# A change to a kernel

A Trainium2 kernel in raw Bass. Each change is traced through the code before it is run; then its result is given, and at the end why.

## The inputs

From the reference program:

~~~python
kernel_name = 'mk_xattn_ffn_d2_seqx_r4_6bf1f6'
~~~

The reference program's inputs, by name, type and shape:

~~~text
x: float32 [16, 128, 512]
ctx_2048: float32 [16, 128, 512]
L0_xattn_Wi: float32 [1536, 16]
L0_xattn_bi: float32 [16]
L0_xattn_Wf: float32 [1536, 16]
L0_xattn_bf: float32 [16]
L0_xattn_ln_scale: float32 [512]
L0_ffn_rms_weight: float32 [512]
L0_ffn_router_w: float32 [512, 8]
L0_ffn_w_gate: float32 [8, 512, 256]
L0_ffn_w_up: float32 [8, 512, 256]
L0_ffn_w_down: float32 [8, 256, 512]
L0_ffn_sw_gate: float32 [512, 256]
L0_ffn_sw_up: float32 [512, 256]
L0_ffn_sw_down: float32 [256, 512]
L1_xattn_q_w: float32 [512, 2048]
L1_xattn_q_b: float32 [2048]
L1_xattn_k_w: float32 [512, 2048]
L1_xattn_k_b: float32 [2048]
L1_xattn_v_w: float32 [512, 2048]
L1_xattn_v_b: float32 [2048]
L1_xattn_ki_w: float32 [512, 2048]
L1_xattn_ki_b: float32 [2048]
L1_xattn_vi_w: float32 [512, 2048]
L1_xattn_vi_b: float32 [2048]
L1_xattn_o_w: float32 [2048, 512]
L1_xattn_o_b: float32 [512]
L1_xattn_nq_s: float32 [2048]
L1_xattn_nkt_s: float32 [2048]
L1_xattn_nki_s: float32 [2048]
L1_ffn_weight: float32 [512, 512]
L1_ffn_bias: float32 [512]
~~~

## The kernel

This version passes the check below. Parts that the changes do not touch are left out, as marked.

~~~python
from contextlib import ExitStack
import numpy as np
import concourse.bass as bass
from concourse import mybir
F32 = mybir.dt.float32
F32R = mybir.dt.float32r
BF16 = mybir.dt.bfloat16
U32 = mybir.dt.uint32
ALU = mybir.AluOpType
ACT = mybir.ActivationFunctionType
AX = mybir.AxisListType.X
P = 128
B, S, D = 16, 128, 512
# ... lines 14 to 16 left out
G = B // GB
# ... lines 18 to 22 left out
H1, DH1 = 16, 128
INNER = H1 * DH1
# ... lines 25 to 38 left out
        self.eng, self.sem, self.base, self.done, self.i, self.per = eng, sem, 0, 0, 0, 0
# ... lines 40 to 48 left out
class Phase:
# ... lines 50 to 66 left out
    def sem(self, name):
        self.sems.append(self.nc.alloc_semaphore(name=f"{self.name}_{name}"))
        return self.sems[-1]
    def hold(self, eng, sem):
        eng.sem_inc(sem, 1)
# ... lines 72 to 79 left out
class RowStats:
# ... lines 81 to 96 left out
    def root(self, act):
        act.wait_ge(self.aggregated, 1)
        self.nc.scalar.activation(self.K.rstd[:], self.K.mv[:, :, 1], ACT.Sqrt, bias=self.K.eps5[:, 0:1]
# ... lines 100 to 118 left out
def values_and_gates(nc, K, M, A, E1, x_split, lead, trail, a, v_dram, tail_dram, split_dram, xn_dram, ct_dram, g_dram):
    with Phase(nc, "values") as ph:
        sb, sem = ph.sb, ph.sem
        QUADS = H1 // 4
        FOURS = [(q, g) for q in range(QUADS) for g in range(G) if (q, g) not in DEFERRED + [TAIL] + LAST_LATE]
        OF = [(q, g * GB + b) for q, g in FOURS for b in range(GB)]
        UNITS = len(OF)
        OPENS = [OF.index((q, 0)) for q in range(QUADS)] + [UNITS]
# ... lines 127 to 129 left out
        GATES = [18 + (UNITS - 13 - 18) // 3 * g for g in range(G)]
# ... lines 131 to 133 left out
        raw = A.gmax[:, 2:4, :].rearrange("p k n -> p (k n)").rearrange("p (c n) -> p c n", c=C)
# ... lines 135 to 137 left out
        out = [sb("out", [P, 4, GB, DH1]), A.out]
# ... lines 139 to 143 left out
        bias = sb("bias", [64, 1])
# ... lines 145 to 158 left out
        turned, lead_done, trail_done, plain_done = sem("turned"), sem("lead_done"), sem("trail_done"), sem("plain_done")
        wl_done, wt_done = sem("wl_done"), sem("wt_done")
        product, even_done, odd_done = sem("product"), sem("even_done"), sem("odd_done")
# ... lines 162 to 172 left out
        ps = K.ps
# ... lines 174 to 176 left out
        def _(sp):
# ... lines 178 to 201 left out
            sp.dma_start(bias[0:H0, :], a["L0_xattn_bi"].rearrange("(h a) -> h a", a=1)).then_inc(gates_loaded, 16)
            sp.dma_start(bias[32:32 + H0, :], a["L0_xattn_bf"].rearrange("(h a) -> h a", a=1)).then_inc(gates_loaded, 16)
# ... lines 204 to 212 left out
            for u in range(UNITS):
# ... lines 214 to 220 left out
                if u % 4 == 2 and u >= 6 and u < 6 + 4 * G:
                    g = (u - 6) // 4
                    sp.wait_ge(trail_done, (g + 1) * C)
# ... lines 224 to 267 left out
        def _(pool):
            own = Own(pool, own_pool)
            nc.gpsimd.memset(w_gate[:], 0.0)
            nc.gpsimd.memset(bias[:], 0.0).then_inc(cleared, 1)
# ... lines 272 to 275 left out
            for q in range(1, QUADS):
                pool.wait_ge(raw_loaded, 16 * q)
                if q > 1:
                    pool.wait_ge(product, OPENS[q - 1])
# ... lines 280 to 291 left out
        def _(act):
# ... lines 293 to 296 left out
            def turn_plain(t):
# ... lines 298 to 300 left out
                act.wait_ge(trail_done, t + 1)
# ... lines 302 to 311 left out
            for u in range(UNITS):
                if u + C < G * C:
                    turn_lead(u + C)
                if u % 2 == 0:
                    room(act, u)
                    act.wait_ge(product, u + 1)
# ... lines 318 to 327 left out
                for g in range(G):
# ... lines 329 to 340 left out
                    if at == 5:
# ... lines 342 to 355 left out
                        nc.scalar.activation(fa, fa, ACT.Ln, bias=1.0).then_inc(sp_done, 1)
# ... lines 357 to 367 left out
        def _(dve):
            own = Own(dve, own_dve)
            def turn_trail(t):
                g, c = divmod(t, C)
                dve.wait_ge(lead_done, t + 1)
                nc.vector.tensor_tensor(trail[:, c, g * N:(g + 1) * N], ps[:, bank(t), :],
                                        lead[:, c, g * N:(g + 1) * N].bitcast(F32), ALU.subtract).then_inc(trail_done, 1)
# ... lines 375 to 392 left out
            def open_gates(g):
# ... lines 394 to 396 left out
                nc.vector.scalar_tensor_tensor(irow[:], ps[0:32, 6, :], bias[0:32, :], part[0:32, :], ALU.add, ALU.add)
                nc.vector.scalar_tensor_tensor(part[32:64, :], ps[32:64, 6, :], bias[32:64, :], part[32:64, :], ALU.add,
# ... lines 399 to 420 left out
            for u in range(UNITS):
                if u + C < G * C:
                    turn_trail(u + C)
                if u % 2 == 1:
                    room(dve, u)
                    dve.wait_ge(product, u + 1)
# ... lines 427 to 460 left out
        def _(pe):
            def turn(t):
# ... lines 463 to 465 left out
                if t >= C:
                    last = t - C if t < C + 2 else t - 2
                    pe.wait_ge(trail_done, last + 1)
# ... lines 469 to 473 left out
            def unit(u):
# ... lines 475 to 477 left out
                if q == 0 and b % GB == 0:
                    pe.wait_ge(trail_done, (b // GB + 1) * C)
# ... lines 480 to 485 left out
                ins.then_inc(product, 1)
            def turn_x(g, c):
# ... lines 488 to 493 left out
                else:
                    pe.wait_ge(trail_done, G * C)
# ... lines 496 to 530 left out
            for u in range(UNITS):
# ... lines 532 to 547 left out
        ins = three_passes(nc, ps[:, TAIL_BANKS[b], :], split[:, 1, 0, c, rows], split[:, 1, 1, c, rows], tail_w[:, 0, c],
                           tail_w[:, 1, c], c == 0, c == C - 1)
    return ins
def heads_and_keys(nc, K, M, A, E1, tail_dram, tail_w, tail_v, ctx_dram, ln_scale, xn_dram, ct_dram, g_dram, split_dram, w_dram, b_dram, k_dram, rk):
    PER = H0
# ... lines 553 to 557 left out
    UNITS = PER * G
    with Phase(nc, "heads") as ph:
        sb, sem = ph.sb, ph.sem
# ... lines 561 to 570 left out
        raw = sb("raw", [P, 2, C, 2 * P])
# ... lines 572 to 589 left out
        product, key_done, ksq_done, total_blank, total_done = (
            sem("product"), sem("key_done"), sem("ksq_done"), sem("total_blank"), sem("total_done"))
# ... lines 592 to 594 left out
        def after(g, n):
            if n < PER:
                return g, n
            return ((g + 1) % G if isinstance(g, int) else within(nc, (g + 1) & (G - 1), G - 1)), n - PER
        def half(g):
            return g % 2 if isinstance(g, int) else within(nc, g & 1, 1)
        def raw_heads(g):
            return hraw[:, bass.ds(half(g), 1)].rearrange("p a b h e -> p (a b h) e")
        def lagging(g, n, step):
            q, m = divmod(n, PER)
            if not isinstance(g, int) or 0 <= (g + q) * PER + m < UNITS:
# ... lines 606 to 614 left out
        def from_unit(g, m, least):
            return not isinstance(g, int) or unit_number(g, m) >= least
# ... lines 617 to 620 left out
        EARLY = (G - 1) * GB
        block = ph.block()
        ps = K.ps
        @block.sync
        def _(sp):
# ... lines 626 to 654 left out
            def body(g, first, last=False):
                for n in range(PER):
# ... lines 657 to 677 left out
                    if n == LAG:
                        if not first:
                            sp.wait_ge(product, g * PER)
# ... lines 681 to 685 left out
                    if n == LAG and last:
# ... lines 687 to 691 left out
                        sp.dma_start(E1.wcol[:], E1.rms.rearrange("(c p) -> p c", p=P), allow_slow_non_contiguous=True
                                     ).then_inc(E1.small_loaded, 16)
                        sp.dma_start(E1.rw[:], E1.router.rearrange("(c p) e -> p c e", p=P)).then_inc(E1.small_loaded, 16)
# ... lines 695 to 701 left out
            for m in range(PER - LAG + 1, PER):
                if unit_number(G - 1, m) + 3 < UNITS:
# ... lines 704 to 706 left out
            sp.wait_ge(masked, UNITS + AHEAD)
            sp.wait_ge(dec_done, UNITS + 2)
# ... lines 709 to 717 left out
            sp.wait_ge(E1.small_loaded, 32)
            for k in range(2):
                sp.wait_ge(raw_loaded[k], 16 * (UNITS // 4))
# ... lines 721 to 726 left out
        def _(pool):
            pool.sem_inc(norm_done, FIRST)
            pool.sem_inc(res_done, FIRST)
# ... lines 730 to 738 left out
            def value(g, count, b):
                if b == 0:
                    pool.wait_ge(loaded_ctx, (count + 1) * GB * 16)
                    if not isinstance(g, int) or g > 1:
# ... lines 743 to 802 left out
            pool.wait_ge(product, (G - 1) * PER)
# ... lines 804 to 817 left out
        def _(act):
            nc.scalar.activation(K.scrap[:], K.ones[:, 0:1], ACT.Exp)
            def exp(g, n, first):
# ... lines 821 to 825 left out
                for b in range(GB):
                    ins = nc.scalar.activation(dec[:, n % 2, b], gmax[:, h // 2 % 4, h % 2 * N + b * S:h % 2 * N + (b + 1) * S],
                                               ACT.Exp, scale=-1.0,
                                               bias=M.nat[:, 0, bass.ds(g1, 1), b, h:h + 1].rearrange("p a h -> p (a h)"))
                ins.then_inc(dec_done, 1)
            def pair(g, k):
                act.wait_ge(pv, g * PER + 2 * k + 2)
                if k == 0 and not (isinstance(g, int) and g == 0):
# ... lines 834 to 849 left out
            def deviation(g):
                act.wait_ge(var_done, g + 1)
                nc.scalar.activation(small[:, 4], small[:, 3], ACT.Sqrt, bias=K.eps6[:, 0:1]).then_inc(std_done, 1)
            def weight_lead(g, m):
                act.wait_ge(raw_loaded[m // 2 % 2], (g * (PER // 4) + m // 4 + 1) * 16)
                if from_unit(g, m, 2):
                    act.wait_ge(product, unit_number(g, m) - 1)
# ... lines 857 to 859 left out
            def keep_key(g, m):
                u = unit_number(g, m)
                if isinstance(g, int) and u == 0:
                    act.wait_ge(kbias_loaded, 16)
                act.wait_ge(product, u + 1)
# ... lines 865 to 867 left out
                nc.scalar.activation(key[:, m % 2, :], ps[:, 6 + m % 2, :], ACT.Identity, bias=kbias[:, m:m + 1]
# ... lines 869 to 872 left out
                nc.scalar.activation(ksq[:, m % 2, :], ps[:, 6 + m % 2, :], ACT.Square, bias=kbias[:, m:m + 1]
# ... lines 874 to 902 left out
            for m in range(PER - LAG, PER + 1):
# ... lines 904 to 909 left out
                if m == PER - LAG + 6:
                    deviation(last)
                    act.wait_ge(early_agg, 1)
                    nc.scalar.activation(K.rstd[:, 0:EARLY], K.mv[:, 0:EARLY, 1], ACT.Sqrt, bias=K.eps5[:, 0:1]
                                         ).then_inc(early_root, 1)
                if m == PER:
                    act.wait_ge(early_ms, 1)
                    nc.scalar.activation(msq[:], msq[:], ACT.Sqrt, bias=K.eps6[:, 0:1]).then_inc(early_rms, 1)
            def keep_tail(b):
                act.wait_ge(tail_product, b + 1)
                if b == 0:
                    act.wait_ge(wt_done, UNITS)
# ... lines 922 to 925 left out
            nc.scalar.activation(rk[:], ps[:, 2, 0:B], ACT.Sqrt, scale=1.0 / INNER, bias=K.eps6[:, 0:1]).then_inc(rk_done, 1)
            keep_tail(1)
            act.wait_ge(late_agg, 1)
            nc.scalar.activation(K.rstd[:, EARLY:], K.mv[:, EARLY:, 1], ACT.Sqrt, bias=K.eps5[:, 0:1]).then_inc(late_root, 1)
# ... lines 930 to 933 left out
            for k in range(2):
                act.wait_ge(key_stored[k], 16 * (UNITS // 2))
# ... lines 936 to 1061 left out
        def _(pe):
# ... lines 1063 to 1086 left out
            def keys(g, m):
                u = unit_number(g, m)
                if m == 0:
                    pe.wait_ge(split_loaded, (g + 1) * 2 * C * 16)
                pe.wait_ge(wt_done, u + 1)
                if from_unit(g, m, 2):
                    pe.wait_ge(ksq_done, u - 1)
                part = lambda k, c: split[:, bass.ds(half(g), 1), k, c, :].rearrange("p a n -> p (a n)")
                for c in range(C):
                    ins = three_passes(nc, ps[:, 6 + m % 2, :], wl[:, m % 2, c, :], wt[:, m % 2, c, :], part(0, c),
                                       part(1, c), c == 0, c == C - 1)
                ins.then_inc(product, 1)
            def body(g, first):
                for n in range(PER):
                    keys_at(g, n, 0, keys, first)
# ... lines 1102 to 1108 left out
            for m in range(PER - LAG, PER):
                keys(G - 1, m)
# ... lines 1111 to 1113 left out
            pe.wait_ge(total_done, UNITS)
# ... lines 1115 to 1120 left out
def mlstm(nc, K, E1, x_split, a, tail_dram, tail_w, tail_v, v_dram, split_dram, ct_dram, k_dram, rk):
    xn_dram = nc.dram_tensor("xn_turned", [C, P, T], F32).ap()
    g_dram = nc.dram_tensor("running_max", [H0 * T], F32).ap()
    with Phase(nc, "mlstm") as ph:
        M, A = Gates(), Ahead()
        M.nat = ph.sb("nat", [P, 2, G, GB, H0])
        A.ctx, A.kT = ph.sb("ctx", [P, GB, D]), ph.sb("kT", [P, C, N])
        A.q, A.gmax = ph.sb("q", [P, 2, N]), ph.sb("gmax", [P, 4, 2 * N])
        A.out = E1.raw[:, 0:4 * GB * DH1].rearrange("p (k b d) -> p k b d", k=4, b=GB)
        A.v_stored = ph.sem("v_stored")
        A.loaded_ctx = ph.sem("loaded_ctx")
        A.g_ring = [ph.sem(f"g_ring{k}") for k in range(4)]
        A.q_ring = [ph.sem(f"q_ring{k}") for k in range(2)]
        A.kT_ring = [ph.sem(f"kT_ring{c}") for c in range(C)]
# ... lines 1135 to 1140 left out
    sb, sem = ph.sb, ph.sem
# ... lines 1142 to 1146 left out
    both = sb("both", [P, B, E])
# ... lines 1148 to 1150 left out
    before = sb("before", [P, P])
# ... lines 1152 to 1185 left out
        own = Own(dve, own_dve)
# ... lines 1187 to 1246 left out
def first_ffn_operands(outer, inner, a):
    E1 = FirstFfn()
    E1.raw, E1.raw_loaded = outer.sb("raw", [P, SHARED]), outer.sem("raw_loaded")
# ... lines 1250 to 1254 left out
    E1.loaded, E1.small_loaded = inner.sem("loaded"), inner.sem("small_loaded")
# ... lines 1256 to 1258 left out
def turned_and_shared(nc, K, R, E1, tail_w, tail_v, v_dram, lead, trail, normal, logits, rows_dram, gate_up_dram, rk, rk_dram):
    UP, DOWN = C * F, 2 * C * F
    GU = C * 2 * F
    EARLY = (G - 1) * GB
    with Phase(nc, "shared") as ph:
        sb, sem = ph.sb, ph.sem
# ... lines 1265 to 1279 left out
        staged, turned, lead_done, trail_done = sem("staged"), sem("turned"), sem("lead_done"), sem("trail_done")
# ... lines 1281 to 1285 left out
        ps = K.ps
# ... lines 1287 to 1320 left out
        def _(act):
            act.wait_ge(ms_done, 1)
            nc.scalar.activation(square[:], square[:], ACT.Sqrt, bias=K.eps6[:, 0:1]).then_inc(rms_done, 1)
            act.wait_ge(E1.small_loaded, 32)
            nc.scalar.activation(rw[:, :, 0, :], E1.rw[:], ACT.Copy).then_inc(rw_lead, 1)
            def turned_rows(g, at):
                for c in chunks(g)[at]:
                    bank = ps[:, 4 * (g % 2) + c, :]
                    act.wait_ge(turned, through(g, c))
                    nc.scalar.activation(lead[:, c, g * N:(g + 1) * N], bank, ACT.Identity, scale=E1.wcol[:, c:c + 1]
# ... lines 1331 to 1334 left out
            def keep_logits(g):
                act.wait_ge(tail_stored, 16)
                act.wait_ge(upright, g + 1)
                nc.scalar.activation(logits[:, g * GB:(g + 1) * GB, :],
                                     logit_bank(g)[:, 0:GB * E].rearrange("p (b e) -> p b e", b=GB),
                                     ACT.Identity).then_inc(logit_done, 1)
# ... lines 1341 to 1357 left out
        def _(dve):
            own = Own(dve, own_late)
            late = slice(EARLY, B)
            own(nc.vector.reciprocal(K.rstd[:, late], K.rstd[:, late]))
            own(nc.vector.tensor_tensor(square[:], K.mv[:, late, 1], K.rstd[:, late], ALU.mult))
            nc.vector.tensor_tensor(square[:], square[:], K.rstd[:, late], ALU.mult).then_inc(ms_done, 1)
# ... lines 1364 to 1373 left out
            own(nc.vector.tensor_tensor(E1.scale[:, late], K.rstd[:, late], square[:], ALU.mult))
            stage_rows(1)
            nc.vector.tensor_tensor(fold[:], K.ident[0:2 * E, 0:E], K.ident[0:2 * E, E:2 * E], ALU.add).then_inc(fold_done, 1)
            dve.wait_ge(E1.small_loaded, 32)
            dve.wait_ge(rw_lead, 1)
            nc.vector.tensor_tensor(rw[:, :, 1, :], E1.rw[:], rw[:, :, 0, :].bitcast(F32), ALU.subtract).then_inc(rw_trail, 1)
            for g in range(G):
                for c in chunks(g):
                    cols = slice(g * N, (g + 1) * N)
                    dve.wait_ge(lead_done, through(g, c))
                    nc.vector.scalar_tensor_tensor(trail[:, c, cols], ps[:, 4 * (g % 2) + c, :], E1.wcol[:, c:c + 1],
                                                   lead[:, c, cols].bitcast(F32), ALU.mult, ALU.subtract
                                                   ).then_inc(trail_done, 1)
# ... lines 1387 to 1408 left out
        def _(act):
            for k in range(2):
                cols = slice(k * D, (k + 1) * D)
                act.wait_ge(trail_done, G * C)
# ... lines 1413 to 1449 left out
        def _(pe):
            def turn_rows(g, at):
                pe.wait_ge(staged, g + 1)
                for c in chunks(g)[at]:
                    if g >= 2:
                        pe.wait_ge(trail_done, through(g - 2, c))
# ... lines 1456 to 1461 left out
            def route(g):
                if g == 0:
                    pe.wait_ge(rw_trail, 1)
                for k, c in enumerate(chunks(g)):
                    cols, w = slice(g * N, (g + 1) * N), rw[:, c].rearrange("p k e -> p (k e)")
                    pe.wait_ge(trail_done, through(g, c))
# ... lines 1468 to 1510 left out
            pe.wait_ge(E1.small_loaded, 32)
# ... lines 1512 to 1523 left out
            pe.wait_ge(trail_done, G * C)
# ... lines 1525 to 1529 left out
def routed_experts(nc, K, R, E1, rows_dram, hid_dram, y_dram, weights, parked, parked_raw, ct_dram, v_w):
# ... lines 1531 to 1536 left out
    with Phase(nc, "routed") as ph:
        sb, sem = ph.sb, ph.sem
# ... lines 1539 to 1544 left out
        raw = [E1.raw[:, 0:GU], sb("raw", [P, GU])[:]]
# ... lines 1546 to 1566 left out
        turned, lead_done, trail_done = sem("turned"), sem("lead_done"), sem("trail_done")
# ... lines 1568 to 1575 left out
        ps = K.ps
# ... lines 1577 to 1583 left out
        def counts(t, least):
            return not isinstance(t[0], int) or number(t) >= least
# ... lines 1586 to 1603 left out
        def from_tile(t, least):
            return not isinstance(t[0], int) or tile_of(t) >= least
# ... lines 1606 to 1696 left out
        def _(act):
# ... lines 1698 to 1773 left out
            def second_slot(t):
# ... lines 1775 to 1777 left out
                if isinstance(t[0], int) and t == (0, 5):
# ... lines 1779 to 1790 left out
        def _(dve):
# ... lines 1792 to 1803 left out
            def trail_of(t):
# ... lines 1805 to 1809 left out
                ins.then_inc(trail_done, 1)
# ... lines 1811 to 1832 left out
            dve.sem_inc(ready, FIRST)
# ... lines 1834 to 1865 left out
        def _(pe):
            def expert_of(t):
                return pe.value_load(R.expert[0:1, bass.ds(number(t), 1)], min_val=0, max_val=E - 1)
            def turn_rows(t):
                n, par = number(t), t[1] % 2
                pe.wait_ge(h_loaded[par], pair(t) * 16 + 16)
                if counts(t, 2):
                    pe.wait_ge(trail_done, n - 1)
# ... lines 1874 to 1876 left out
            def gate_up(t, e):
                n, par = number(t), t[1] % 2
                pe.wait_ge(ready, e + 1)
                pe.wait_ge(trail_done, n + 1)
# ... lines 1881 to 1942 left out
def queries(nc, K, R, A, L, parked, wo, q_ahead, y_dram, w_dram, b_dram, q_dram, v_dram, rstd, tern_w, tern_dram):
    W2 = 2 * P
    FIRST_HEADS = 8
    EARLY = FIRST_HEADS // 2
    HEADS_RING = 3
    RING = 4
    with Phase(nc, "queries") as ph:
        sb, sem = ph.sb, ph.sem
# ... lines 1951 to 1956 left out
        head = sb("head", [P, HEADS_RING, N])
# ... lines 1958 to 1961 left out
        raw = [sb("raw", [P, C, W2])[:], A.rkb[:].rearrange("p k n -> p (k n)").rearrange("p (c n) -> p c n", c=C)]
        wl = sb("wl", [P, EARLY, C, W2], F32R)
        bias = sb("bias", [P, H1])
# ... lines 1965 to 1967 left out
        raw_loaded, bias_loaded = [sem("raw_loaded0"), sem("raw_loaded1")], sem("bias_loaded")
# ... lines 1969 to 1972 left out
        turned, lead_done, trail_done = sem("turned"), sem("lead_done"), sem("trail_done")
        wl_done, wt_done, product, head_done, sq_done, total_done = (
            sem("wl_done"), sem("wt_done"), sem("product"), sem("head_done"), sem("sq_done"), sem("total_done"))
        q_stored = [sem(f"q_stored{k}") for k in range(HEADS_RING)]
        tern_loaded, abs_done, tern_sum, scaled, edged, low_done, tern_done, tern_turned, tern_copied, tern_stored = (
            sem("tern_loaded"), sem("abs_done"), sem("tern_sum"), sem("scaled"), sem("edged"), sem("low_done"),
# ... lines 1979 to 1991 stand in the diff
        def trail(g, c):
            return rows_split[:, g, 1, c, :]
        UNITS = [(h, g) for g in range(G) for h in range(FIRST_HEADS)]
        UNITS += [(h, g) for h in range(FIRST_HEADS, H1 - 4) for g in range(G)]
        UNITS += [(h, g) for g in range(G) for h in range(H1 - 4, H1)]
        SUMMED = {len(UNITS) - 4 * (G - 1 - g) + 2: g for g in range(G - 1)}
        PAIRS = H1 // 2
        CUTS = {}
        for g in range(G - 1):
            through = max(u for u, (h, of) in enumerate(UNITS) if of == g) + 1
            CUTS[through], CUTS[through + 1] = (4 * g, 4 * g + 1), (4 * g + 2, 4 * g + 3)
        LAST = [max(u for u, (h, g) in enumerate(UNITS) if h // 2 == p) for p in range(PAIRS)]
        TURNS = {FIRST_HEADS * g + at: [(g + 1) * C + c for c in cs] for g in range(G - 1) for at, cs in ((5, (0, 1)), (6, (2, 3)))}
# ... lines 2005 to 2007 left out
        def _(sp):
# ... lines 2009 to 2013 left out
            sp.dma_start(bias[:], b_dram.rearrange("(h p) -> p h", p=P), allow_slow_non_contiguous=True).then_inc(bias_loaded, 16)
            def load_ahead(kind):
                for tile, rows_in, by_element, late in A.loads:
                    if late == kind:
                        sp.dma_start(tile, rows_in, allow_slow_non_contiguous=by_element
                                     ).then_inc(ahead_loaded if kind else small_loaded, 16)
# ... lines 2020 to 2030 left out
            for u, (h, g) in enumerate(UNITS):
# ... lines 2032 to 2050 left out
                if u == 54:
                    sp.wait_ge(wt_done, 2 * PAIRS)
                    load_ahead(3)
                    sp.wait_ge(product, LAST[5] + 1)
                    for k in range(HEADS_RING):
                        sp.wait_ge(q_stored[k], 16 * len(range(k, 4, HEADS_RING)))
                    for j in range(4):
                        sp.dma_start(q_ahead[:, j, :], q_dram[j, :, 0:N]).then_inc(q_loaded, 16)
                sp.wait_ge(head_done, u + 1)
                sp.dma_start(q_dram[h, :, g * N:(g + 1) * N], head[:, u % HEADS_RING, :]).then_inc(q_stored[u % HEADS_RING], 16)
            sp.wait_ge(small_loaded, 16 * sum(late == 0 for *_, late in A.loads))
# ... lines 2062 to 2069 stand in the diff
                if b >= RING:
                    pool.wait_ge(acc_done, b - RING + 1)
                for j in range(2):
                    nc.gpsimd.indirect_dma_start(
                        out=y[:, b % RING, j, :], out_offset=None, in_=y_dram,
                        in_offset=bass.IndirectOffsetOnAxis(ap=R.slot[:, j, b:b + 1], axis=0)
                    ).then_inc(fetched[b % RING], 16)
            for p in range(EARLY, PAIRS):
                pool.wait_ge(raw_loaded[p % 2], 16 * (p // 2 + 1))
                pool.wait_ge(product, LAST[p - EARLY] + 1)
# ... lines 2080 to 2083 left out
            pool.wait_ge(small_loaded, 16 * sum(late == 0 for *_, late in A.loads))
            for b in range(B):
                pool.wait_ge(product, BIASED + b)
# ... lines 2087 to 2090 left out
        def _(act):
# ... lines 2092 to 2097 left out
            def root(g):
                act.wait_ge(aggregated, g + 1)
                nc.scalar.activation(K.rstd[:, g * GB:(g + 1) * GB], K.mv[:, g * GB:(g + 1) * GB, 1], ACT.Sqrt,
                                     bias=K.eps5[:, 0:1]).then_inc(rooted, 1)
            def turn_lead(t):
                g, c = divmod(t, C)
                act.wait_ge(turned, t + 1)
                nc.scalar.activation(lead(g, c), ps[:, bank(t), :], ACT.Copy).then_inc(lead_done, 1)
            def keep_late(n):
                i, b = LATE[n]
                if n:
# ... lines 2109 to 2114 stand in the diff
            for n in range(1, 5):
                keep_late(n)
            root(0)
            for n in range(5, BEFORE_TURN):
                keep_late(n)
            for t in range(C):
                turn_lead(t)
            weight_lead(2)
            for n in range(BEFORE_TURN, len(LATE)):
                keep_late(n)
            weight_lead(3)
# ... lines 2126 to 2139 stand in the diff
                    turn_lead(t)
                for i in CUTS.get(u, ()):
                    act.wait_ge(wo_loaded, 16 * len(A.pieces))
                    nc.scalar.activation(wo[:, i, 0], A.raw[:, i], ACT.Copy).then_inc(wo_lead, 1)
                if u == 33:
# ... lines 2145 to 2151 left out
            nc.scalar.activation(rstd[:], ps[:, 6, 0:B], ACT.Sqrt, scale=1.0 / INNER, bias=K.eps6[:, 0:1]
                                 ).then_inc(std_done, 1)
        @block.vector
        def _(dve):
# ... lines 2156 to 2190 left out
            def turn_trail(t):
                g, c = divmod(t, C)
                dve.wait_ge(lead_done, t + 1)
                nc.vector.tensor_tensor(trail(g, c), ps[:, bank(t), :], lead(g, c).bitcast(F32), ALU.subtract
                                        ).then_inc(trail_done, 1)
            def add_square(u):
                h, g = UNITS[u]
# ... lines 2198 to 2201 left out
                else:
                    dve.wait_ge(total_done, max(v for v in range(u) if UNITS[v][1] == g) + 1)
                    nc.vector.tensor_tensor(t, t, sq[:, u % 2, :], ALU.add).then_inc(total_done, 1)
            weight_trail(0)
            weight_trail(1)
            for b in range(GB):
                add_expert_rows(b)
            normalise(0)
            for t in range(C):
# ... lines 2211 to 2221 stand in the diff
                for t in TURNS.get(u, ()):
                    turn_trail(t)
                for i in CUTS.get(u, ()):
                    dve.wait_ge(wo_lead, i + 1)
                    nc.vector.tensor_tensor(wo[:, i, 1], A.raw[:, i], wo[:, i, 0].bitcast(F32), ALU.subtract
                                            ).then_inc(wo_trail, 1)
# ... lines 2228 to 2236 left out
                    nc.vector.tensor_scalar(low, tern, edge[:, 1:2], None, ALU.is_lt).then_inc(low_done, 1)
                if u == 37:
                    dve.wait_ge(low_done, 1)
                    nc.vector.scalar_tensor_tensor(tern, tern, edge[:, 0:1], low, ALU.is_gt, ALU.subtract
                                                   ).then_inc(tern_done, 1)
# ... lines 2242 to 2247 stand in the diff
            def turn(t):
                g, c = divmod(t, C)
                pe.wait_ge(staged, g + 1)
                if t >= C:
                    pe.wait_ge(trail_done, t - C + 1 if t < C + 2 else t - 1)
# ... lines 2253 to 2265 left out
            for n in range(1, BEFORE_TURN):
# ... lines 2267 to 2269 left out
            for n in range(BEFORE_TURN, len(LATE)):
                late_unit(n)
            def group_sums(g):
                pe.wait_ge(total_done, max(v for v, unit in enumerate(UNITS) if unit[1] == g) + 1)
                for b in range(g * GB, (g + 1) * GB):
                    ins = nc.tensor.matmul(ps[:, 6, b:b + 1], total[:, b * S:(b + 1) * S], K.ones[:, 0:1],
                                           start=True, stop=True)
                return ins
# ... lines 2278 to 2284 stand in the diff
                else:
# ... lines 2286 to 2291 stand in the diff
                for t in TURNS.get(u, ()):
                    turn(t)
                if u == 34:
                    pe.wait_ge(abs_done, 1)
                    nc.tensor.matmul(ps[:, 6, 0:1], K.ones[:], rows[:], start=True, stop=True).then_inc(tern_sum, 1)
# ... lines 2297 to 2310 left out
def attend_weights(ph, o_w, o_b, v_b, nq, nk, k_dram, v_dram, rk_dram):
    A = Weights()
    A.raw = ph.sb("raw", [P, H1, D])
    A.kcol, A.qcol, A.vbias = (ph.sb(n, [P, H1]) for n in ("kcol", "qcol", "vbias"))
    A.obias = ph.sb("obias", [P, D])
    A.rkb = ph.sb("rkb", [P, 2, N])
    A.k, A.v = ph.sb("k", [P, 4, N]), ph.sb("v", [P, 4, GB, DH1])
    A.pieces = [(A.raw[:, 2 * k:2 * k + 2], o_w[2 * k * P:2 * (k + 1) * P, :].rearrange("(h p) d -> p h d", p=P))
                for k in range(H1 // 2)]
    A.loads = [(A.obias[:], o_b.partition_broadcast(P), False, 0),
               (A.rkb[:, 0, :], rk_dram[0:N].partition_broadcast(P), False, 3),
               (A.k[:], k_dram[0:4, :, 0:N].rearrange("h p t -> p h t"), False, 2),
               (A.v[:].rearrange("p h b e -> p h (b e)"), v_dram[0:4, :, 0:GB, :].rearrange("h l b e -> l h (b e)"), False, 2)]
    A.loads += [(t[:], d.rearrange("(h p) -> p h", p=P), True, 0) for t, d in ((A.kcol, nk), (A.qcol, nq), (A.vbias, v_b))]
    return A
def attend_and_last(nc, K, A, L, wo, q_ahead, q_dram, k_dram, v_dram, rq, rk_dram, tern_dram, out):
    QUADS = H1 // 4
    IT = G * QUADS
    EARLY = (G - 1) * GB
    with Phase(nc, "attend") as ph:
        sb, sem = ph.sb, ph.sem
        raw = A.raw
        ol, kn, tern_bias = sb("ol", [P, 2, 4, N], F32R), sb("kn", [P, 2, N]), sb("tern_bias", [P, D])
# ... lines 2334 to 2340 left out
        kcol, qcol, vbias, obias = A.kcol, A.qcol, A.vbias, A.obias
        rkb = A.rkb
# ... lines 2343 to 2351 left out
        col_done = sem("col_done")
        CUT = H1 - 4
        kn_done, scores, max_done, exp_done, sum_done, prob_done = (
            sem("kn_done"), sem("scores"), sem("max_done"), sem("exp_done"), sem("sum_done"), sem("prob_done"))
# ... lines 2356 to 2358 left out
        def group(it):
            return it >> 2 if isinstance(it, int) else within(nc, it >> 2, G - 1)
        def quad_of(it):
            return it & 3 if isinstance(it, int) else within(nc, it & 3, QUADS - 1)
        def half(g):
            return g % 2 if isinstance(g, int) else within(nc, g & 1, 1)
# ... lines 2365 to 2372 left out
        def ahead(it, par, j, d, step):
            q, k = divmod(j + d, 4)
            if not isinstance(it, int) or 0 <= it + q < IT:
# ... lines 2376 to 2380 left out
        tern_loaded, staged, rows_turned, lead_done, trail_done, product, y_done, stored = (
            sem("tern_loaded"), sem("staged"), sem("rows_turned"), sem("lead_done"), sem("trail_done"),
            sem("product"), sem("y_done"), sem("stored"))
        early, late = slice(0, EARLY), slice(EARLY, B)
        block = ph.block()
        ps = K.ps
        @block.sync
        def _(sp):
# ... lines 2389 to 2401 left out
            def load_rkb(g):
                sp.dma_start(rkb[:, bass.ds(half(g), 1), :].rearrange("p a n -> p (a n)"),
                             rk_dram[bass.ds(g * N, N)].partition_broadcast(P)).then_inc(rkb_loaded, 16)
            def loads(it):
                for j in range(4):
                    sp.wait_ge(kn_done, (it - 1) * 4 + j + 1)
# ... lines 2408 to 2410 left out
                    if not (isinstance(i, int) and i == 0):
# ... lines 2412 to 2415 left out
                    if not (isinstance(i, int) and i == 0):
# ... lines 2417 to 2420 left out
            for it in range(1, QUADS):
                loads(it)
            with sp.Fori(1, G) as g:
                loads(g * QUADS)
                load_rkb(within(nc, (g + 1) & (G - 1), G - 1))
# ... lines 2426 to 2431 stand in the diff
                load_v(IT - 1, j)
            sp.wait_ge(rkb_loaded, 16 * G)
            sp.dma_start(tern_bias[:], L.bias_dram.partition_broadcast(P)).then_inc(tern_bias_loaded, 16)
            sp.wait_ge(scores, IT * 4)
            sp.dma_start(ternT.rearrange("p c d -> p (c d)").bitcast(F32), tern_dram).then_inc(tern_loaded, 16)
# ... lines 2437 to 2441 left out
        def _(pool):
            pool.sem_inc(wo_ready, QUADS - 1)
# ... lines 2444 to 2449 left out
            pool.sem_inc(wo_ready, 1 + IT - QUADS)
# ... lines 2451 to 2462 left out
        def _(act):
            for first in (exp_done, probT_done,):
                act.sem_inc(first, FIRST)
            nc.scalar.activation(K.scrap[:], K.ones[:, 0:1], ACT.Exp)
            def softmax(it, j):
# ... lines 2468 to 2470 left out
                for b in range(GB):
                    ins = nc.scalar.activation(prob[:, j % 2, b, :], ps[:, j % 2, b * S:(b + 1) * S], ACT.Exp,
                                               bias=row[:, j % 2, 1, b:b + 1], scale=rq[:, bass.ds(g * GB + b, 1)],
# ... lines 2474 to 2478 left out
            def head(it, par, j):
                act.wait_ge(mixed, it * 4 + j + 1)
                ph.hold(act, held_act)
                nc.scalar.activation(ol[:, par, j, :], ps[:, 4 + j % 2, :], ACT.Identity,
                                     bias=vbias[:, bass.ds(quad_of(it) * 4 + j, 1)]).then_inc(ol_done, 1)
            def weight_lead(i):
                nc.scalar.activation(wol[:, i], raw[:, i], ACT.Copy).then_inc(wol_done, 1)
            def body(it, par):
                for j in range(4):
                    ahead(it, par, j, 1, lambda i, p, k: softmax(i, k))
                    ahead(it, par, j, -1, head)
                    turned(it, j)
                    if isinstance(it, int) and it == 1:
# ... lines 2492 to 2495 left out
            nc.scalar.activation(K.rstd[:, early], K.mv[:, early, 1], ACT.Sqrt, bias=K.eps5[:, 0:1]).then_inc(early_root, 1)
            head(IT - 1, 1, 3)
            act.wait_ge(shifted, 1)
            act.wait_ge(wo_ready, QUADS)
            for b in range(EARLY):
                nc.scalar.activation(L.normal[:, b, :], K.x[:, b, :], ACT.Identity, scale=K.rstd[:, b:b + 1],
                                     bias=L.shift[:, b:b + 1]).then_inc(normal_done, 1)
# ... lines 2503 to 2507 left out
            act.wait_ge(late_agg, 1)
            nc.scalar.activation(K.rstd[:, late], K.mv[:, late, 1], ACT.Sqrt, bias=K.eps5[:, 0:1]).then_inc(late_root, 1)
            for g in range(1, G):
                leads(g)
        @block.vector
# ... lines 2513 to 2520 stand in the diff
                if j == 0 and not (isinstance(it, int) and it < QUADS):
                    dve.wait_ge(rkb_loaded, group(it) * 16)
                nc.vector.scalar_tensor_tensor(kn[:, j % 2, :], k[:, j, :], kcol[:, bass.ds(quad_of(it) * 4 + j, 1)],
                                               rkb[:, bass.ds(half(group(it)), 1), :].rearrange("p a n -> p (a n)"), ALU.mult, ALU.mult).then_inc(kn_done, 1)
            def peak(it, j):
# ... lines 2526 to 2550 left out
            def body(it, par):
                for j in range(4):
                    ahead(it, par, j, -6, lambda i, p, k: add(i, k))
                    ahead(it, par, j, 3, lambda i, p, k: keys(i, k))
# ... lines 2555 to 2557 left out
                    if isinstance(it, int) and it >= IT - 2:
                        slot = (it - IT + 2) * 4 + j
                        if slot < 6:
                            for b in (2 * slot, 2 * slot + 1):
                                row_stats.batch(b)
                        if slot == 6:
                            dve.wait_ge(row_stats.summed, EARLY)
# ... lines 2565 to 2573 stand in the diff
            blocks(dve, body)
            rest(IT - 1, 1, 3)
            dve.wait_ge(early_root, 1)
            own(nc.vector.reciprocal(K.rstd[:, early], K.rstd[:, early]))
            nc.vector.scalar_tensor_tensor(L.shift[:], K.mv[:, early, 0], -1.0, K.rstd[:, early], ALU.mult, ALU.mult
                                           ).then_inc(shifted, 1)
            add(IT - 2, 2)
            add(IT - 2, 3)
            def trails(g):
                for c in range(C):
                    dve.wait_ge(lead_done, g * C + c + 1)
                    nc.vector.tensor_tensor(trail[:, g, c, :], ps[:, c, :], lead[:, g, c, :].bitcast(F32), ALU.subtract
                                            ).then_inc(trail_done, 1)
            def finish(g):
                for b in range(g * GB, (g + 1) * GB):
                    dve.wait_ge(product, b + 1)
# ... lines 2590 to 2603 left out
            nc.vector.reciprocal(K.rstd[:, late], K.rstd[:, late]).then_inc(late_inverted, 1)
# ... lines 2605 to 2615 left out
        def _(pe):
            for first in (final,):
                pe.sem_inc(first, FIRST)
            def n_before(it, j):
                return not isinstance(it, int) or it * 4 + j >= 2
            def score(it, j):
                if not (isinstance(it, int) and it == 0):
                    pe.wait_ge(q_ring[j], it * 16)
# ... lines 2624 to 2632 stand in the diff
                if n_before(it, j):
                    pe.wait_ge(probT_done, FIRST + it * 4 + j - 1)
                for b in range(GB):
                    ins = nc.tensor.transpose(ps[:, 2 + j % 2, b * S:(b + 1) * S], prob[:, j % 2, b, :], K.ident[:])
                ins.then_inc(prob_T, 1)
            def mix(it, j):
                pe.wait_ge(probT_done, FIRST + it * 4 + j + 1)
                if not (isinstance(it, int) and it == 0):
# ... lines 2641 to 2647 left out
            def output(it, par, b):
# ... lines 2649 to 2651 left out
                if not isinstance(it, int) or it * GB + b >= 2:
# ... lines 2653 to 2671 left out
            def turn_rows(g):
# ... lines 2673 to 2676 left out
                for c in range(C):
                    if g:
                        pe.wait_ge(trail_done, (g - 1) * C + c + 1)
# ... lines 2680 to 2683 left out
            def products(g):
                pe.wait_ge(trail_done, (g + 1) * C)
                for b in range(g * GB, (g + 1) * GB):
# ... lines 2687 to 2695 left out
                    ins.then_inc(product, 1)
# ... lines 2697 to 2714 left out
def two_layers(nc, a, out):
# ... lines 2716 to 2718 left out
    v_dram = nc.dram_tensor("v_heads", [H1, S, B, DH1], F32).ap()
# ... lines 2720 to 2729 left out
    tail_v = nc.alloc_sbuf_tensor_at("tail_v", [P, 4, GB, DH1], F32, offset=TAIL_V)
# ... lines 2731 to 2734 left out
    with ExitStack() as stack:
# ... lines 2736 to 2742 left out
        K.ps = stack.enter_context(nc.psum_tensor("banks", [P, 8, 512], F32))
# ... lines 2744 to 2760 left out
        L = LastWeights()
# ... lines 2762 to 2789 left out
~~~

## The check

Each version is built for the chip and then run in the instruction-level simulator with its race detector on. The run must end, and the outputs must be finite and agree with the reference within bounds. A version can fail by a data race, a semaphore race, a deadlock, NaN or inf, wrong values, a read of memory that it has not written, or a refusal by the build. The simulator fills memory that was never written with NaN and refuses most reads of bytes that still belong to an earlier tile.

## Change 1, to the kernel above

~~~diff
--- before.py
+++ after.py
@@ -1979,13 +1979,13 @@
             sem("tern_done"), sem("tern_turned"), sem("tern_copied"), sem("tern_stored"))
         small_loaded, wo_loaded, wo_lead, wo_trail, bias_done = (
             sem("small_loaded"), sem("wo_loaded"), sem("wo_lead"), sem("wo_trail"), sem("bias_done"))
-        q_loaded = sem("q_loaded")
+        q_loaded, col_done, kn_begun = sem("q_loaded"), sem("col_done"), sem("kn_begun")
         sums, std_done, rq_done, ahead_loaded = sem("sums"), sem("std_done"), sem("rq_done"), sem("ahead_loaded")
         late_product, late_kept, late_stored = sem("late_product"), sem("late_kept"), sem("late_stored")
         block = ph.block()
         ps = K.ps
         LATE = [(i, b) for i in range(len(DEFERRED)) for b in range(GB)]
-        BEFORE_TURN = 7
+        BEFORE_TURN = 8
         BIASED = 36
         def lead(g, c):
             return rows_split[:, g, 0, c, :]
@@ -2062,8 +2062,9 @@
             sp.wait_ge(ahead_loaded, 16 * sum(late > 0 for *_, late in A.loads))
             sp.wait_ge(wo_loaded, 16 * len(A.pieces))
             sp.wait_ge(q_loaded, 16 * 4)
+            A.last_stored, A.last_count = q_stored[(len(UNITS) - 1) % HEADS_RING], 16 * ((len(UNITS) - 1) // HEADS_RING + 1)
             for k in range(HEADS_RING):
-                sp.wait_ge(q_stored[k], 16 * len(range(k, len(UNITS), HEADS_RING)))
+                sp.wait_ge(q_stored[k], 16 * len(range(k, len(UNITS) - 1, HEADS_RING)))
         @block.gpsimd
         def _(pool):
             for b in range(B):
@@ -2109,6 +2110,11 @@
                     act.wait_ge(late_product, n)
                 nc.scalar.activation(values[i][:, :, b, :], ps[:, LATE_BANKS[n % 4], :].rearrange("p (h e) -> p h e", h=4), ACT.Copy
                                      ).then_inc(late_kept, 1)
+            def keep_head(u, h):
+                if u >= HEADS_RING:
+                    act.wait_ge(q_stored[u % HEADS_RING], 16 * (u // HEADS_RING))
+                nc.scalar.activation(head[:, u % HEADS_RING, :], ps[:, u % 4, :], ACT.Identity, bias=bias[:, h:h + 1]
+                                     ).then_inc(head_done, 1)
             keep_late(0)
             weight_lead(0)
             weight_lead(1)
@@ -2126,14 +2132,14 @@
             act.wait_ge(bias_loaded, 16)
             for u, (h, g) in enumerate(UNITS):
                 act.wait_ge(product, u + 1)
-                if u >= HEADS_RING:
-                    act.wait_ge(q_stored[u % HEADS_RING], 16 * (u // HEADS_RING))
-                nc.scalar.activation(head[:, u % HEADS_RING, :], ps[:, u % 4, :], ACT.Identity, bias=bias[:, h:h + 1]
-                                     ).then_inc(head_done, 1)
+                if u < len(UNITS) - 1:
+                    keep_head(u, h)
                 if u >= 2:
                     act.wait_ge(total_done, u - 1)
                 nc.scalar.activation(sq[:, u % 2, :], ps[:, u % 4, :], ACT.Square, bias=bias[:, h:h + 1]
                                      ).then_inc(sq_done, 1)
+                if u == len(UNITS) - 1:
+                    keep_head(u, h)
                 if u % FIRST_HEADS == 3 and u // FIRST_HEADS + 1 < G:
                     root(u // FIRST_HEADS + 1)
                 for t in TURNS.get(u, ()):
@@ -2211,11 +2217,24 @@
                 turn_trail(t)
             for p in range(2, EARLY):
                 weight_trail(p)
+            def first_keys():
+                dve.wait_ge(small_loaded, 16 * sum(late == 0 for *_, late in A.loads))
+                nc.vector.scalar_tensor_tensor(A.kcol[:], A.kcol[:], DH1 ** -0.5, A.qcol[:], ALU.mult, ALU.mult
+                                               ).then_inc(col_done, 1)
+                dve.wait_ge(col_done, 1)
+                dve.wait_ge(ahead_loaded, 16 * sum(late > 0 for *_, late in A.loads))
+                dve.wait_ge(wo_trail, 2)
+                for j in range(2):
+                    ins = nc.vector.scalar_tensor_tensor(A.raw[:, j, :], A.k[:, j, :], A.kcol[:, j:j + 1], A.rkb[:, 0, :],
+                                                         ALU.mult, ALU.mult)
+                ins.then_inc(kn_begun, 1)
             for u in range(len(UNITS)):
                 g, k = divmod(u, FIRST_HEADS)
                 ahead = g + 1 < G
                 if ahead and k < GB:
                     add_expert_rows((g + 1) * GB + k)
+                if u == len(UNITS) - 1:
+                    first_keys()
                 add_square(u)
                 if ahead and k == GB - 1:
                     normalise(g + 1)
@@ -2242,6 +2261,7 @@
             dve.wait_ge(std_done, 1)
             nc.vector.reciprocal(rstd[:], rstd[:]).then_inc(rq_done, 1)
             dve.wait_ge(rq_done, 1)
+            dve.wait_ge(kn_begun, 1)
             dve.wait_ge(wo_trail, 4 * (G - 1))
         @block.tensor
         def _(pe):
@@ -2278,7 +2298,7 @@
             for u, (h, g) in enumerate(UNITS):
                 p = h // 2
                 pe.wait_ge(wt_done, 2 * p + 2)
-                if u < FIRST_HEADS * G and h == 0:
+                if u < FIRST_HEADS * G and h == 0 and g:
                     pe.wait_ge(trail_done, (g + 1) * C)
                 if u >= 4:
                     pe.wait_ge(sq_done, u - 3)
@@ -2286,6 +2306,8 @@
                     pe.wait_ge(late_kept, len(LATE) - 3 + LATE_BANKS.index(u))
                 w = slice(h % 2 * P, (h % 2 + 1) * P)
                 for c in range(C):
+                    if u == 0:
+                        pe.wait_ge(trail_done, c + 1)
                     ins = three_passes(nc, ps[:, u % 4, :], wl[:, p % EARLY, c, w], wt[:, p % EARLY, c, w], lead(g, c),
                                        trail(g, c), c == 0, c == C - 1)
                 ins.then_inc(product, 1)
@@ -2426,6 +2448,7 @@
                 for it in range(1, QUADS):
                     loads(g * QUADS + it)
             sp.wait_ge(scores, (IT - 2) * 4 + 4)
+            sp.wait_ge(A.last_stored, A.last_count)
             load_q(IT - 1, 3)
             for j in range(1, 4):
                 sp.wait_ge(mixed, (IT - 2) * 4 + j + 1)
@@ -2513,8 +2536,8 @@
         def _(dve):
             for first in (acc_done, ot_done,):
                 dve.sem_inc(first, FIRST)
+            dve.sem_inc(kn_done, 2)
             own = Own(dve, own_dve)
-            own(nc.vector.scalar_tensor_tensor(kcol[:], kcol[:], DH1 ** -0.5, qcol[:], ALU.mult, ALU.mult))
             def keys(it, j):
                 if not (isinstance(it, int) and it == 0):
                     dve.wait_ge(k_ring[j], it * 16)
@@ -2565,9 +2588,8 @@
                             for b in range(EARLY):
                                 ins = nc.vector.bn_aggr(K.mv[:, b, :], K.stats[:, b, :])
                             ins.then_inc(early_agg, 1)
-            keys(0, 0)
-            keys(0, 1)
             peak(0, 0)
+            dve.wait_ge(A.last_stored, A.last_count)
             keys(0, 2)
             divide(0, 0)
             peak(0, 1)
@@ -2624,9 +2646,11 @@
                 pe.wait_ge(kn_done, it * 4 + j + 1)
                 if n_before(it, j):
                     pe.wait_ge(exp_done, FIRST + it * 4 + j - 1)
+                first_two = isinstance(it, int) and it == 0 and j < 2
+                keys = raw[:, j] if first_two else kn[:, j % 2]
                 for b in range(GB):
                     s = slice(b * S, (b + 1) * S)
-                    ins = nc.tensor.matmul(ps[:, j % 2, s], q[:, j, s], kn[:, j % 2, s], start=True, stop=True)
+                    ins = nc.tensor.matmul(ps[:, j % 2, s], q[:, j, s], keys[:, s], start=True, stop=True)
                 ins.then_inc(scores, 1)
             def turn_prob(it, j):
                 pe.wait_ge(prob_done, it * 4 + j + 1)
~~~

### Trace

1. Hunks in order.
 - `queries`: new semaphores `col_done` and `kn_begun`; `BEFORE_TURN` goes from 7 to 8.
 - Sync tail: `A.last_stored` and `A.last_count` are set, and the closing wait omits the last store.
 - Scalar: `keep_head` is factored out; for the last unit Square runs before Identity.
 - Vector: `first_keys` writes `A.kcol` and `A.raw[:, 0:2]`; a `kn_begun` wait is added at the end.
 - Tensor: unit 0 waits `trail_done` per chunk.
 - `attend` sync: a wait on the last store before `load_q(IT - 1, 3)`.
 - `attend` vector: `kn_done` is preset by 2; the kcol scaling, `keys(0, 0)` and `keys(0, 1)` go; a wait precedes `keys(0, 2)`.
 - `score`: heads 0 and 1 of iteration 0 read `raw[:, j]`.

2. Sizes. `N` slices equal one 512-column bank and `GB * S` columns, so GB = 4, G = 4, C = 4. UNITS holds 8·4 + 4·4 + 4·4 = 64 units; the last, 63, is (15, 3). Its head slot is 63 % 3 = 0 and its PSUM bank is 63 % 4 = 3.

3. Counts of the stores. Slot 0 receives units 0, 3, ..., 63, which is 22 stores, so 352. `A.last_count` is 16·(63 // 3 + 1) = 16·22 = 352. The reduced loop waits 21·16 = 336 on each slot: units 0..60, 1..61 and 2..62. Only unit 63 may be in flight at the end. Could 336 on slot 0 be reached by partial increments of unit 63? `keep_head(63)` first waits `q_stored[0] >= 16·21`, so the store of unit 60 is complete before unit 63's store is issued. That closes the shared-count hazard.

4. Last unit on ScalarE. `product >= 64`, then `total_done >= 62`, Square into `sq[:, 1]`, then `keep_head`. Both read bank 3 on the same engine. Does anything write bank 3 once `sq_done` reaches 64? The loop ends at 63, so no unit 67 exists, and the printed `group_sums` writes bank 6. `head_done` still rises once per unit in order, 64 in all, so sync at u = 63 gets its 64. No cycle arises, since Square needs no head store.

5. `BEFORE_TURN` = 8. ScalarE keeps late units 5, 6, 7 before `turn_lead`; TensorE computes 1..7 before the turns. Both sides use the same constant. `root(0)` still precedes `keep_late(5)`, so `normalise(0)` is not delayed behind the turns. `LATE_BANKS`, `bank(t)` and the body of `late_unit` are left out; the printed order on the two engines remains matched.

6. Unit 0. Chunk c waits `trail_done >= c + 1`. `turn_trail` increments in t order and itself waits `lead_done >= t + 1`, so both `lead(0, c)` and `trail(0, c)` are ready. For g = 1, 2, 3 the old wait, 8, 12 or 16, remains. The rest of group 0 follows unit 0 on the same queue, which has then waited for 4.

7. `first_keys`, run at u = 63 on VectorE. The late == 0 loads are obias, kcol, qcol and vbias: 64. The late > 0 loads are rkb, k and v: 48. Sync issues kind 3 at u = 54 after `wt_done >= 16`, so rkb no longer serves as the raw weight ring. That sync point needs `product` only to LAST[5] + 1 = 48, so VectorE at 63 does not block it. The in-place kcol write is followed by a `col_done` wait; this is needed because the Trainium skill's vector page says DRAIN does not make a same-engine read after write safe, and it is present.

8. Does writing `A.raw[:, 0]` and `A.raw[:, 1]` overtake their readers? CUTS handles i = 0..3 for g = 0, and `wo_trail >= 2` covers the VectorE reads of 0 and 1. Those in turn waited `wo_lead >= i + 1`, so the ScalarE reads are over too. `wo_loaded` is awaited in full before that, so the loads have landed. `CUT = H1 - 4` points to 12..15 as what `attend` still takes from raw; the call sites of `weight_lead(i)` are left out.

9. Operands. Three SBUF tensors of [128, 512] fp32 and a [128, 1] scalar are legal on VectorE. `raw[:, j]` is [128, 512] fp32, and `keys[:, s]` has the same shape as the old `kn[:, j % 2, s]`. `kn_begun` follows the second product on an in-order queue and is awaited by VectorE before the phase ends.

10. `attend` counts. Preset 2, then `keys(0, 2)` brings `kn_done` to 3. `score(0, 0)` and `score(0, 1)` wait 1 and 2. `loads(1)` waits kn_done 1 for j = 0; the old k was read by `first_keys`, finished in the earlier phase. The removed kcol scaling now happens once in `first_keys`, so later `keys` calls use scaled kcol. The removed keys calls carried no ring or rkb wait for iteration 0. `kn[:, 0]` is next written by `keys(0, 2)`; any wait on `scores` in it is unchanged.

11. The in-flight store of unit 63 has two hazards. Its DRAM target is `q_dram[15]`, columns 1536 to 2047; the reader is `load_q(15, 3)`, and sync waits 352 just before it. Its source is `head[:, 0, :]`, 2 KiB per partition, whose phase ends. VectorE waits 352 before the first `kn` write. Whether some other `attend` tile lies on those bytes depends on allocation lines left out.

12. Does the semaphore live long enough? `q_stored` comes from `sem`, and `self.sems.append(...)` collects it in the queries phase. Other semaphores crossing phases, such as `A.v_stored`, come from an enclosing phase. If the exit of `Phase` clears that list, an unfinished store would race with the clear, and the 352 waits would then starve. The exit lines are left out, so this stays open. No printed line clears the semaphore.

13. Weighing. Every printed count closes, and both consumers of the pending store have a wait. The riskiest new access is reuse of `head` slot 0 by `kn`, closed by `dve.wait_ge(A.last_stored, A.last_count)`. The remaining danger is semaphore lifetime across the phase boundary, which would show as a semaphore race or a hang. On the printed lines the forecast is a pass, with moderate confidence.

Verdict before the run: it passes the check (chance of passing: 56 in 100).

### Result

The version passed the check.

## Why change 1 passed

A near version failed with a data race:

~~~text
PsumBankConflict: PSUM bank conflict (core 0): DVE READ(banks) and the earlier Activation READ(banks) both use PSUM bank 3, partitions 0-31, and nothing orders them: the earlier instruction is Activation instruction #1308 and engine DVE is only synchronized with Activation instructions through #1307.
Prior Instruction I-12270 : ACT Activation wait:S[queries_total_done]>=62 out=[dt.float32@queries_sq_set+512:[[1024, 128], [1, 512]]] in=[dt.float32@banks_set+1536:[[4096, 128], [1, 512]], dt.float32@queries_bias_set+15:[[16, 128], [1, 1]], 1, 0] func=ActivationFunctionType.Square  update:S[queries_sq_done]++1
[cut]
~~~

From that version to this one (the hunks that bear on the fault; 3 others are left out):

~~~diff
--- before.py
+++ after.py
@@ -2110,4 +2111,9 @@
                 nc.scalar.activation(values[i][:, :, b, :], ps[:, LATE_BANKS[n % 4], :].rearrange("p (h e) -> p h e", h=4), ACT.Copy
                                      ).then_inc(late_kept, 1)
+            def keep_head(u, h):
+                if u >= HEADS_RING:
+                    act.wait_ge(q_stored[u % HEADS_RING], 16 * (u // HEADS_RING))
+                nc.scalar.activation(head[:, u % HEADS_RING, :], ps[:, u % 4, :], ACT.Identity, bias=bias[:, h:h + 1]
+                                     ).then_inc(head_done, 1)
             keep_late(0)
             weight_lead(0)
@@ -2128,12 +2134,11 @@
                 act.wait_ge(product, u + 1)
                 if u < len(UNITS) - 1:
-                    if u >= HEADS_RING:
-                        act.wait_ge(q_stored[u % HEADS_RING], 16 * (u // HEADS_RING))
-                    nc.scalar.activation(head[:, u % HEADS_RING, :], ps[:, u % 4, :], ACT.Identity, bias=bias[:, h:h + 1]
-                                         ).then_inc(head_done, 1)
+                    keep_head(u, h)
                 if u >= 2:
                     act.wait_ge(total_done, u - 1)
                 nc.scalar.activation(sq[:, u % 2, :], ps[:, u % 4, :], ACT.Square, bias=bias[:, h:h + 1]
                                      ).then_inc(sq_done, 1)
+                if u == len(UNITS) - 1:
+                    keep_head(u, h)
                 if u % FIRST_HEADS == 3 and u // FIRST_HEADS + 1 < G:
                     root(u // FIRST_HEADS + 1)
@@ -2213,11 +2218,4 @@
             for p in range(2, EARLY):
                 weight_trail(p)
-            def keep_last(u):
-                h, _ = UNITS[u]
-                dve.wait_ge(product, u + 1)
-                dve.wait_ge(bias_loaded, 16)
-                dve.wait_ge(q_stored[u % HEADS_RING], 16 * (u // HEADS_RING))
-                nc.vector.tensor_scalar(head[:, u % HEADS_RING, :], ps[:, u % 4, :], bias[:, h:h + 1], None, ALU.add
-                                        ).then_inc(head_done, 1)
             def first_keys():
                 dve.wait_ge(small_loaded, 16 * sum(late == 0 for *_, late in A.loads))
@@ -2238,5 +2236,4 @@
                 if u == len(UNITS) - 1:
                     first_keys()
-                    keep_last(u)
                 add_square(u)
                 if ahead and k == GB - 1:
~~~

For the last unit, 63, two instructions read PSUM bank 3: the Square into `sq` and the Identity into `head`. Here both are ScalarE instructions. `if u == len(UNITS) - 1:` followed by `keep_head(u, h)` issues the Identity after the Square on the same queue, so no second engine enters the bank. The original loop also kept both reads on that engine.

The near version instead ran `keep_last` on VectorE. It waited for `product` 64, `bias_loaded` and `q_stored` 16·21 = 336, but for no `sq_done` increment from unit 63. Its message describes that Square: a `queries_total_done` wait of 62 = 63 − 1, `banks_set+1536` for bank 3, bias column 15. It says DVE was synchronized only through Activation #1307 while the Square is #1308. The DVE partner is cut from the message; on the lines shown, the `tensor_scalar` in `keep_last` is the only VectorE read of that bank at unit 63, and the repair removes it.

The deciding rule is in the message: two engines' unordered accesses to one bank conflict, even two reads. The Trainium skill's PSUM page agrees, listing reads against reads under `PSUM_COLLISION`, and calls the ScalarE queue strict FIFO. The chip's behaviour for these versions: not run.

The trace in hindsight. The forecast was right. Step 4 decided it: "Both read bank 3 on the same engine".

Step 7 is false in "needs `product` only to LAST[5] + 1 = 48": sync reaches u = 54 after `head_done` 54, hence 54 products. That is still below 63, so no cycle follows.

Step 10 is empty rather than false in "any wait on `scores` in it is unchanged": the printed `keys` holds none, only `k_ring` and `rkb_loaded`. In the first trip `score` reads `raw[:, j]`, so `kn[:, 0]` has no earlier reader there.

Step 13's ranking rests on a guess that `kn` reuses `head`; the near version broke at bank 3 instead. Steps 5, 8, 11 and 12 leaned on left-out lines. The run settles step 12's doubt for the simulator: no semaphore race or hang.

To carry over. When a PSUM read moves to another engine to save time, check every other reader of that bank, not only writers: keep the reads on one queue, or make sure that something, such as a wait, orders the two engines.
